# A change to a kernel

A Trainium2 kernel in raw Bass. Each change is traced through the code before it is run; then its result is given, and at the end why.

## The inputs

From the reference program:

~~~python
kernel_name = 'mk_early_fusion_d1_tok_img2048_r4_c209aa'
~~~

The reference program's inputs, by name, type and shape:

~~~text
x: float32 [8, 192, 64, 2]
txt: float32 [8, 128, 512]
L0_tok_log_dt: float32 [192]
L0_tok_B_ri: float32 [192, 64, 2]
L0_tok_inv_A_real: float32 [192, 64]
L0_tok_A_imag: float32 [192, 64]
L0_attn_Wq: float32 [512, 512]
L0_attn_Wk: float32 [512, 128]
L0_attn_Wv: float32 [512, 128]
L0_attn_Wo: float32 [512, 512]
L0_ffn_w1: float32 [2048, 512]
L0_ffn_b1: float32 [2048]
L0_ffn_w2: float32 [512, 2048]
L0_ffn_b2: float32 [512]
~~~

## The kernel

This version passes the check below. Parts that the changes do not touch are left out, as marked.

~~~python
from contextlib import ExitStack
import numpy as np
import concourse.bass as bass
from concourse import mybir
from concourse.alu_op_type import AluOpType as ALU
ACT = mybir.ActivationFunctionType
AX = mybir.AxisListType
F32 = mybir.dt.float32
BF16 = mybir.dt.bfloat16
P = 128
BATCH, TOK, TXT, D = 8, 192, 128, 512
SEQ = TOK + TXT
NS = 64
HEADS, KV, DK = 32, 8, 16
GQ = HEADS // KV
INNER = 2048
KC = D // P
# ... lines 18 to 30 left out
def spread(ap, axis, n):
    ap = ap.unsqueeze(axis)
    shape = list(ap.shape)
    shape[axis] = n
    return ap.to_broadcast(shape)
class Chain:
    def __init__(self, engine, sem, base=0):
        self.engine, self.sem, self.k, self.base = engine, sem, 0, base
# ... lines 39 to 57 left out
def state_space_tables(nc, env, x, log_dt, B_ri, inv_A, A_imag, masks_d, cols):
    colA, colA2, colB, colB2, colY1, colY2, C1, C2 = cols
    HN = 2 * NS
    with ExitStack() as ctx:
        sb = lambda n, s, d=F32: ctx.enter_context(nc.sbuf_tensor(n, s, d))
        sem = lambda n: ctx.enter_context(nc.semaphore(n))
# ... lines 64 to 85 left out
        S = lambda i: small[:, i, :]
# ... lines 87 to 113 left out
        def _(pool):
# ... lines 115 to 117 left out
            nc.gpsimd.tensor_copy(env["identb"][:, :], ident[:, :])
# ... lines 119 to 141 left out
        def _(dve):
# ... lines 143 to 261 left out
            twice = lambda ap: spread(kt(ap), 2, 2)
# ... lines 263 to 272 left out
            g_r, g_i = spread(S(GR), 1, LV), spread(S(GI), 1, LV)
# ... lines 274 to 308 left out
def state_space_rows(nc, env, cols, hrows):
# ... lines 310 to 312 left out
    with ExitStack() as ctx:
        sb = lambda n, s, d=F32: ctx.enter_context(nc.sbuf_tensor(n, s, d))
        sem = lambda n: ctx.enter_context(nc.semaphore(n))
# ... lines 316 to 323 left out
        def factors(pair, c):
            h = slice(c * HC, (c + 1) * HC)
            a, b = pair
            if a is C1 or a is C2:
                return (spread(a[:, :, h].rearrange("p k h -> p h k"), 3, LV),
                        spread(b[:, :, h].rearrange("p k h -> p h k"), 2, LV))
            return (spread(a[:, :, h].rearrange("p k h -> p h k"), 2, LV),
                    spread(b[:, :, h].rearrange("p k h -> p h k"), 3, LV))
# ... lines 332 to 403 left out
def batch_pairs(engine, body, count=BATCH):
    for slot in range(2):
        body(slot, 0, slot)
    with engine.Fori(1, count // 2) as i:
        for slot in range(2):
# ... lines 409 to 411 left out
        self.engine, self.sem, self.per = engine, sem, None
# ... lines 413 to 422 left out
def weights(nc, env, Wq, Wk, Wv, Wo, w1, b1, w2, b2, txt, hrows):
    with ExitStack() as ctx:
        sb = lambda n, s, d=F32: ctx.enter_context(nc.sbuf_tensor(n, s, d))
        sem = lambda n: ctx.enter_context(nc.semaphore(n))
# ... lines 427 to 433 left out
        identb = env["identb"]
# ... lines 435 to 453 left out
        def splits():
            for w, (src, n) in enumerate(((Wq, D), (Wk, KV * DK), (Wv, KV * DK), (Wo, D))):
# ... lines 456 to 472 left out
        def _(sp):
            for w, (src, n) in enumerate(((Wq, D), (Wk, KV * DK), (Wv, KV * DK), (Wo, D))):
# ... lines 475 to 524 left out
        def _(pe):
            for u in range(U):
# ... lines 527 to 529 left out
                for j in range(KC):
                    last = nc.tensor.transpose(psw[u % 4][:, j, :], wsign[:, u % RING, j * P:(j + 1) * P], identb[:, :])
# ... lines 532 to 535 left out
def project(nc, env, hrows, qscr, kscr):
    NT = 3
    with ExitStack() as ctx:
        sb = lambda n, s, d=F32: ctx.enter_context(nc.sbuf_tensor(n, s, d))
        sem = lambda n: ctx.enter_context(nc.semaphore(n))
# ... lines 541 to 596 left out
        def _(dve):
# ... lines 598 to 600 left out
            def body(n, i, slot):
# ... lines 602 to 620 left out
                for u in range(UN):
# ... lines 622 to 626 left out
                    E, O = psE[2 * b][0:r, 0:SEQ], psE[2 * b + 1][0:r, 0:SEQ]
# ... lines 628 to 630 left out
            batch_pairs(dve, body)
        @block.gpsimd
        def _(pool):
            pool.wait_ge(s_zc, 1)
            def body(n, i, slot):
                pool.wait_ge(s_ve, n + 1)
                nc.gpsimd.tensor_tensor(rstd[:, :], ve[:, :], half[:, :], ALU.pow).then_inc(s_rs, 1)
                for u in range(UN):
                    r = P if u < 2 else 64
                    b = (3 * slot + u) % 2
                    pool.wait_ge(s_m, 4 * (UN * n + u) + 4)
                    if not (isinstance(n, int) and n == 0 and u == 0):
                        pool.wait_ge(s_rl, UN * n + u)
                    nc.gpsimd.tensor_tensor(rot[0:r, 0, 0, :], m[0:r, b, 0, :], m[0:r, b, 1, :], ALU.subtract).then_inc(s_rot, 1)
                    nc.gpsimd.tensor_tensor(rot[0:r, 0, 1, :], m[0:r, b, 2, :], m[0:r, b, 3, :], ALU.add).then_inc(s_rot, 1)
                    pool.wait_ge(s_rh, UN * n + u + 1)
                    nc.gpsimd.tensor_tensor(parts[0:r, u % 2, 1], rot[0:r, 0], parts[0:r, u % 2, 0], ALU.subtract).then_inc(s_rl, 1)
            batch_pairs(pool, body)
        @block.scalar
        def _(act):
            def body(n, i, slot):
                for k in range(KC):
                    act.wait_ge(s_t, KC * n + k + 1)
                    if k == 0 and (not isinstance(n, int) or n >= 2):
                        act.wait_ge(s_qk, UN * (n - 1))
                        act.wait_ge(s_v, n - 1)
                    nc.scalar.copy(zh[:, slot, k, :], psT[k % 2][:, 0:SEQ]).then_inc(s_zh, 1)
                for u in range(UN):
                    r = P if u < 2 else 64
                    act.wait_ge(s_rot, 2 * (UN * n + u) + 2)
                    ps = u % 2
                    if not isinstance(n, int) or n >= 1 or u == 2:
                        act.wait_ge(s_st[ps], (128 * n if u == 0 else 64 * n if u == 1 else 128 * n + 64))
                    nc.scalar.copy(parts[0:r, ps, 0], rot[0:r, 0]).then_inc(s_rh, 1)
                act.wait_ge(s_v, n + 1)
                nc.scalar.copy(V[:, n], psV[:, 0:3 * P].rearrange("p (t g d) -> p t g d", t=3, g=KV)).then_inc(s_vout, 1)
            batch_pairs(act, body)
        @block.tensor
        def _(pe):
            def body(n, i, slot):
                pe.wait_ge(s_z, n + 1)
                for k in range(KC):
                    if not (isinstance(n, int) and n == 0 and k < 2):
                        pe.wait_ge(s_zl, KC * n + k - 1)
                    for t in range(NT):
                        r = P if t < 2 else 64
                        last = nc.tensor.transpose(psT[k % 2][:, t * P:t * P + r], Z[0:r, t, k * P:(k + 1) * P], ident[0:r, 0:r])
                    last.then_inc(s_t, 1)
                pe.wait_ge(s_zh, KC * n + KC)
                pe.wait_ge(s_zl, KC * n + KC)
                H, L = zh[:, slot], zl[:, slot]
                for u in range(UN):
                    r = P if u < 2 else 64
                    b = (3 * slot + u) % 2
                    if not (isinstance(n, int) and n == 0 and u < 2):
                        pe.wait_ge(s_m, 4 * (UN * n + u) - 4)
                    for eo in range(2):
                        w = (lambda t, k: t[:, k, u, eo, :]) if u < 2 else (lambda t, k: t[:, k, 0, eo, :])
                        wh, wl = (env["wqh"], env["wql"]) if u < 2 else (env["wkh"], env["wkl"])
                        for k in range(KC):
                            o = psE[2 * b + eo][0:r, 0:SEQ]
                            nc.tensor.matmul(o, w(wh, k), H[:, k, :], start=(k == 0), stop=False)
                            nc.tensor.matmul(o, w(wh, k), L[:, k, :], start=False, stop=False)
                            last = nc.tensor.matmul(o, w(wl, k), H[:, k, :], start=False, stop=(k == KC - 1))
                    last.then_inc(s_qk, 1)
                if not isinstance(n, int) or n >= 1:
                    pe.wait_ge(s_vout, n)
                for t, (r, p0) in enumerate(((P, 0), (P, 0), (64, 0), (64, 64))):
                    c = min(t, 2)
                    tok = slice(c * P, c * P + r)
                    o = psV[p0:p0 + r, c * P:c * P + P]
                    for k in range(KC):
                        nc.tensor.matmul(o, H[:, k, tok], env["wvh"][:, k, :], start=(k == 0), stop=False)
                        nc.tensor.matmul(o, H[:, k, tok], env["wvl"][:, k, :], start=False, stop=False)
                        last = nc.tensor.matmul(o, L[:, k, tok], env["wvh"][:, k, :], start=False, stop=(k == KC - 1))
                last.then_inc(s_v, 1)
            batch_pairs(pe, body)
def attention(nc, env, hrows, qscr, kscr, mscr, h1):
    NT = 3
    EXTRAS = (0, 0, 0, 0, 0, 2, 1, 2)
# ... lines 711 to 719 stand in the diff
        mx2 = sb("mx2", [P, HEADS // 2])
        mh = sb("mh", [P, 2, 2, HEADS], BF16)
        mh2 = sb("mh2", [P, 2, HEADS // 2], BF16)
        mT, mT2 = sb("mT", [2 * HEADS, 2 * P], BF16), sb("mT2", [HEADS, P], BF16)
        prob = sb("prob", [P, 2, GQ, 512])
        prob2 = sb("prob2", [P, 2, 8, 64])
        O = sb("O", [P, KV, NT * P])
        rinv = sb("rinv", [P, 2, NT, 16])
        keep = sb("keep", [P, 2])
        att = sb("att", [P, NT, D])
        ah, al = sb("ah", [P, KC, SEQ], BF16), sb("al", [P, KC, SEQ], BF16)
        psM = [ctx.enter_context(nc.psum_tensor(f"psM{i}", [P, 512], F32)) for i in range(2)]
        psS = [ctx.enter_context(nc.psum_tensor(f"psS{i}", [P, 2, 512], F32)) for i in range(2)]
        psP = ctx.enter_context(nc.psum_tensor("psP", [P, 8, 64], F32))
        psO = ctx.enter_context(nc.psum_tensor("psO", [P, 512], F32))
        V, ident, identb, hide, hide2, hideT, hideT2 = (env[n] for n in ("V", "ident", "identb", "hide", "hide2", "hideT", "hideT2"))
        s_zero, s_clear, s_ozero = [sem(f"s_stack_cleared{i}") for i in range(2)], sem("s_v_cleared"), sem("s_o_cleared")
        s_x = [sem(f"s_x2_{i}") for i in range(2)]
        s_wo, s_res = sem("s_wo"), sem("s_residual")
        s_in = [sem(f"s_in{i}") for i in range(2)]
        s_mrow = [sem(f"s_mrow{i}") for i in range(2)]
        s_mst, s_mt = sem("s_m_stored"), sem("s_m_turned")
        s_use, s_free = sem("s_small_bank_full"), sem("s_small_bank_free")
        s_kk, s_exp, s_k2, s_e2 = sem("s_scores"), sem("s_exp"), sem("s_scores2"), sem("s_exp2")
        s_pv, s_o = sem("s_pv"), sem("s_o_out")
        s_split, s_norm, s_ah, s_vn = sem("s_split_steps"), sem("s_norm_steps"), sem("s_ah"), sem("s_vn")
        s_hst = [sem(f"s_h1_stored{i}") for i in range(2)]
        block = ctx.enter_context(nc.Block())
        LOADS = 6
        def first(n, k=1):
            return isinstance(n, int) and n < k
        def over_batches(engine, body):
            for n in range(2):
                body(n, 0, n)
            with engine.Fori(1, BATCH // 2 - 1) as i:
                for slot in range(2):
                    body(2 * i + slot, i, slot)
            for n in range(BATCH - 2, BATCH):
                body(n, n // 2, n % 2)
        last = lambda n: isinstance(n, int) and n == BATCH - 1
        PRE, PER = 5 * KV + 1, 5 * KV + 1 + sum(EXTRAS) + 5
        def uses(n, j):
            return j if first(n, 0) else PRE + PER * n + j
        def maxima_at(n, g):
            return 5 * g if first(n, 0) else (0 if last(n) else 5 * g) + sum(EXTRAS[:g])
        def extras_at(n, g):
            return maxima_at(n, g) + (0 if last(n) else 5)
        def turn_at(n):
            return maxima_at(n, KV)
        def tail_at(n):
            return maxima_at(n, KV) + (0 if last(n) else 1)
        def output_use(n, half, t):
            return tail_at(n) + t if half else (extras_at(n, 5) + t if t < 2 else extras_at(n, 6))
        def back_use(n, k):
            return extras_at(n, 7) + k if k < 2 else tail_at(n) + NT + k - 2
        @block.sync
        def _(sp):
# ... lines 777 to 783 stand in the diff
                kv = kscr[n].rearrange("h r e p t -> (r e p) h t")
                for dst, src in ((q[0:32], qv), (q[32:48], qv[0:16]), (km[0:16], kv[0:16]), (km[16:48], kv),
                                 (ke[0:16], kv[0:16]), (ke[16:48], kv)):
                    sp.dma_start(dst, src).then_inc(s_in[slot], 16)
            def load_rows(n, i, slot):
                if not first(n, 2):
                    sp.wait_ge(s_hst[slot], 32 * i)
                sp.dma_start(X[:, slot, 0:2, :], hrows[n, 0:2 * P, :].rearrange("(t p) d -> p t d", p=P)).then_inc(s_x[slot], 16)
                sp.dma_start(X[0:64, slot, 2, :], hrows[n, 2 * P:SEQ, :]).then_inc(s_x[slot], 16)
            def rows(n, i, slot):
                sp.wait_ge(s_free, uses(n - 1, turn_at(n - 1) + 1))
                sp.dma_start(mscr[n].rearrange("r h t -> (r h) t")[:, 0:2 * P], mT[:, :]).then_inc(s_mst, 16)
                sp.dma_start(mscr[n].rearrange("r (g e) t -> (r g) e t", e=2)[:, :, 2 * P:SEQ],
                             mT2[:, :].rearrange("p (e t) -> p e t", e=2)).then_inc(s_mst, 16)
                sp.wait_ge(s_mst, 32 * n + 32)
                sp.dma_start(qs[slot][48:50], mscr[n]).then_inc(s_mrow[slot], 16)
            def store(n, i, slot):
                sp.wait_ge(s_res, NT * n + NT)
                sp.dma_start(h1[n, 0:2 * P, :].rearrange("(t p) d -> p t d", p=P), X[:, slot, 0:2, :]).then_inc(s_hst[slot], 16)
                sp.dma_start(h1[n, 2 * P:SEQ, :], X[0:64, slot, 2, :]).then_inc(s_hst[slot], 16)
            def around(n, i, slot):
                load(n + 2, i + 1, slot)
                rows(n + 1, i + slot, 1 - slot)
                store(n, i, slot)
                load_rows(n + 2, i + 1, slot)
            for slot in range(2):
                load(slot, 0, slot)
                load_rows(slot, 0, slot)
            rows(0, 0, 0)
            for slot in range(2):
                around(slot, 0, slot)
            with sp.Fori(1, BATCH // 2 - 1) as i:
                for slot in range(2):
                    around(2 * i + slot, i, slot)
            rows(BATCH - 1, BATCH // 2 - 1, 1)
            for slot in range(2):
                store(BATCH - 2 + slot, BATCH // 2 - 1, slot)
            for slot in range(2):
                sp.wait_ge(s_hst[slot], 32 * BATCH // 2)
# ... lines 823 to 829 stand in the diff
            nc.gpsimd.memset(Vn[:, :, 0:2, :, DK:2 * DK], 1.0).then_inc(s_clear, 1)
            nc.gpsimd.memset(Vn[:, :, 2:4, :, :], 0.0).then_inc(s_clear, 1)
            pool.wait_ge(s_clear, 3)
            nc.gpsimd.memset(Vn[0:64, :, 2, :, DK:2 * DK], 1.0).then_inc(s_clear, 1)
            nc.gpsimd.memset(Vn[64:P, :, 3, :, DK:2 * DK], 1.0).then_inc(s_clear, 1)
            nc.gpsimd.memset(keep[0:64, 0:1], 1.0).then_inc(s_clear, 1)
            nc.gpsimd.memset(keep[64:P, 1:2], 1.0).then_inc(s_clear, 1)
            pool.wait_ge(s_clear, 7)
        @block.tensor
        def _(pe):
            def bank(n, j, slot):
                if not (isinstance(n, int) and uses(n, j) < 2):
# ... lines 842 to 848 stand in the diff
                        nc.tensor.matmul(o[:, h * P:h * P + P], q[:, GQ * g + h, 0:P], k[:, g, 0:P], start=(h == 0), stop=False, skip_group_check=True)
                    nc.tensor.matmul(o[:, :].rearrange("p (h k) -> p h k", h=GQ), identb[:, :], spread(hide, 1, GQ), start=False, stop=True, skip_group_check=True).then_inc(s_use, 1)
                    return
                head = GQ * g + 2 * ((unit - 1) % 2)
                if unit < 3:
                    for h in range(2):
                        nc.tensor.matmul(o[:, h * 2 * P:(h + 1) * 2 * P], q[:, head + h, P:2 * P], k[:, g, 0:2 * P],
                                         start=(h == 0), stop=False, skip_group_check=True)
# ... lines 857 to 866 stand in the diff
                nc.tensor.transpose(o[0:HEADS, 2 * P:3 * P], mh2[:, :, :].rearrange("p r h -> p (r h)"), identb[:, :])
                for t in range(2):
                    last_mm = nc.tensor.transpose(o[0:2 * HEADS, t * P:(t + 1) * P], mh[:, t].rearrange("p r h -> p (r h)"), identb[:, :])
                last_mm.then_inc(s_use, 1)
            def turn_outputs(n, half, t, slot):
                pe.wait_ge(s_o, KV * n + 4 * half + 4)
                o = bank(n, output_use(n, half, t), slot)
                for c in range(4):
                    last_mm = nc.tensor.transpose(o[:, c * P:(c + 1) * P], O[:, 4 * half + c, t * P:(t + 1) * P], ident[:, :])
                last_mm.then_inc(s_use, 1)
            def turn_back(n, k, slot):
                pe.wait_ge(s_free, uses(n, output_use(n, k // 2, NT - 1)) + 1)
                o = bank(n, back_use(n, k), slot)
                for t in range(NT):
                    r = P if t < 2 else 64
                    last_mm = nc.tensor.transpose(o[:, t * P:t * P + r], att[0:r, t, k * P:(k + 1) * P], ident[0:r, 0:r])
                last_mm.then_inc(s_use, 1)
            def output_product(n, half):
                pe.wait_ge(s_free, uses(n, back_use(n, 2 * half + 1)) + 1)
                if half == 0:
                    pe.wait_ge(s_exp, 2 * KV * (n + 1))
                for t in range(NT):
                    r = P if t < 2 else 64
                    tok = slice(t * P, t * P + r)
                    o = psS[t // 2][0:r, t % 2, :]
                    for k in (2 * half, 2 * half + 1):
                        nc.tensor.matmul(o, ah[:, k, tok], env["woh"][:, k, :], start=(k == 0), stop=False)
                        nc.tensor.matmul(o, ah[:, k, tok], env["wol"][:, k, :], start=False, stop=False)
                        last_mm = nc.tensor.matmul(o, al[:, k, tok], env["woh"][:, k, :], start=False, stop=(k == KC - 1))
# ... lines 896 to 902 stand in the diff
                if g == 0 and not first(n):
                    pe.wait_ge(s_res, NT * n)
                for h in range(2):
                    o = psS[pair][:, h, :]
                    head = GQ * g + 2 * pair + h
                    nc.tensor.matmul(o[:, 0:SEQ], k[:, g, 0:P], q[:, head, :], start=True, stop=False, skip_group_check=True)
                    nc.tensor.matmul(o[:, SEQ:512], k[:, g, P:2 * P], q[:, head, P:SEQ], start=False, stop=False, skip_group_check=True)
                    for c in (0, SEQ):
# ... lines 911 to 925 stand in the diff
                    if not (first(n) and g == 0):
                        pe.wait_ge(s_o, KV * n + g)
                    pe.wait_ge(s_e2, 2 * n + g // 4 + 1)
                pe.wait_ge(s_exp, 2 * (KV * n + g) + pair + 1)
                for h in (2 * pair, 2 * pair + 1):
                    o = psO[32 * h:32 * h + 32, :]
                    p = prob[:, g % 2, h, :]
                    nc.tensor.matmul(o[:, 0:SEQ], Vn[:, n_slot, 0, g, :], p[:, 0:SEQ], start=True, stop=False, skip_group_check=True)
                    nc.tensor.matmul(o[:, P:SEQ], Vn[:, n_slot, 1, g, :], p[:, SEQ:512], start=False, stop=False, skip_group_check=True)
                    last_mm = nc.tensor.matmul(o[:, 2 * P:SEQ], Vn[:, n_slot, 2 + h % 2, g, :], prob2[:, g // 4, 2 * (g % 4) + h // 2, :],
                                               start=False, stop=True, skip_group_check=True)
                if pair:
                    last_mm.then_inc(s_pv, 1)
            def body(n, i, slot):
                pe.wait_ge(s_mrow[slot], 16 * i + 16)
                pe.wait_ge(s_vn, n + 1)
                if not last(n):
                    pe.wait_ge(s_in[1 - slot], 16 * LOADS * (i + 1 + slot))
                def maxima(g, *units):
                    if not last(n):
                        for unit in units:
                            maximum(n, g, unit, slot)
                for g in range(KV):
                    if g % 4 == 0:
                        scores2(n, g // 4, slot)
# ... lines 951 to 961 stand in the diff
                        turn_outputs(n, 0, 0, slot)
                        turn_outputs(n, 0, 1, slot)
                    if g == 6:
                        turn_outputs(n, 0, 2, slot)
                    if g == 7:
                        turn_back(n, 0, slot)
                        turn_back(n, 1, slot)
                for pair in range(2):
                    values(n, KV - 1, pair, slot)
                if not last(n):
                    turn_maxima(n, slot)
                for t in range(NT):
                    turn_outputs(n, 1, t, slot)
                output_product(n, 0)
                for k in (2, 3):
                    turn_back(n, k, slot)
                output_product(n, 1)
            pe.wait_ge(s_in[0], 16 * LOADS)
            for g in range(KV):
                for unit in range(5):
                    maximum(-1, g, unit, 1)
            turn_maxima(-1, 1)
            over_batches(pe, body)
        @block.scalar
        def _(act):
            def exps(n, g):
                for pair in range(2):
                    act.wait_ge(s_kk, 2 * (KV * n + g) + pair + 1)
                    if pair == 0 and not (first(n) and g < 2):
                        act.wait_ge(s_pv, KV * n + g - 1)
                    nc.scalar.activation(prob[:, g % 2, 2 * pair:2 * pair + 2, :], psS[pair][:, :, :], ACT.Exp, scale=DK ** -0.5).then_inc(s_exp, 1)
            def out(n, g):
                act.wait_ge(s_pv, KV * n + g + 1)
                nc.scalar.copy(O[:, g, 0:SEQ], psO[:, 0:SEQ]).then_inc(s_o, 1)
            def parts(n, k, slot):
                act.wait_ge(s_use, uses(n, back_use(n, k)) + 1)
                nc.scalar.copy(ah[:, k, :], psM[(1 + slot + back_use(n, k)) % 2][:, 0:SEQ]).then_inc(s_ah, 1)
            def body(n, i, slot):
                for g in range(KV):
                    if g % 4 == 0:
                        act.wait_ge(s_k2, 2 * n + g // 4 + 1)
                        if not first(n):
                            act.wait_ge(s_pv, KV * (n - 1) + g + 4)
                        nc.scalar.activation(prob2[:, g // 4], psP[:, :, :], ACT.Exp, scale=DK ** -0.5).then_inc(s_e2, 1)
                    exps(n, g)
                    if g:
                        out(n, g - 1)
                for k in range(2):
                    parts(n, k, slot)
                out(n, KV - 1)
                for k in (2, 3):
                    parts(n, k, slot)
            over_batches(act, body)
        @block.vector
        def _(dve):
            split, norm = Steps(dve, s_split), Steps(dve, s_norm)
            def bank(n, j, slot):
                dve.wait_ge(s_use, uses(n, j) + 1)
                return psM[(1 + slot + j) % 2]
            def maximum(n, g, unit, slot=1):
                o = bank(n, maxima_at(n, g) + unit, slot)
                h = GQ * g + 2 * ((unit - 1) % 2)
                if unit == 0:
                    to, of = mx[:, 0, GQ * g:GQ * g + GQ], o[:, :].rearrange("p (h k) -> p h k", h=GQ)
                elif unit < 3:
                    to, of = mx[:, 1, h:h + 2], o[:, :].rearrange("p (h k) -> p h k", h=2)
                else:
                    to, of = mx2[:, h // 2:h // 2 + 1], o[:, 0:SEQ]
                nc.vector.tensor_reduce(to, of, AX.X, ALU.max, negate=True).then_inc(s_free, 1)
            def split_maxima(n, slot=1):
                b = turn_at(n)
                split.begin(n + 1)
                dve.wait_ge(s_free, uses(n, b))
                split.link(nc.vector.tensor_copy(mh[:, :, 0, :], mx[:, :, :]))
                split.link(nc.vector.tensor_copy(mh2[:, 0, :], mx2[:, :]))
                split.wait()
                nc.vector.tensor_tensor(mh[:, :, 1, :], mx[:, :, :], mh[:, :, 0, :], ALU.subtract)
                nc.vector.tensor_tensor(mh2[:, 1, :], mx2[:, :], mh2[:, 0, :], ALU.subtract).then_inc(s_mt, 1)
                split.end()
                o = bank(n, b, slot)[:, :].bitcast(BF16)
                if not (isinstance(n, int) and n < 0):
                    dve.wait_ge(s_mst, 32 * (n + 1))
                nc.vector.tensor_copy(mT[:, :], o[0:2 * HEADS, 0:2 * P])
                nc.vector.tensor_copy(mT2[:, :], o[0:HEADS, 2 * P:3 * P]).then_inc(s_free, 1)
            def place_values(n, slot):
                if not first(n, 2):
                    dve.wait_ge(s_pv, KV * (n - 1))
                nc.vector.tensor_scalar(Vn[:, slot, 0:2, :, 0:DK], V[:, n, 0:2], 1.0, None, ALU.mult)
                for side in range(2):
                    v = nc.vector.tensor_scalar(Vn[:, slot, 2 + side, :, 0:DK], V[:, n, 2], keep[:, side:side + 1], None, ALU.mult)
                v.then_inc(s_vn, 1)
            def normalise(n, half, t, slot):
                r = P if t < 2 else 64
                o = bank(n, output_use(n, half, t), slot)[0:r, :].rearrange("p (h c) -> p h c", c=2 * DK)
                norm.link(nc.vector.reciprocal(rinv[0:r, half, t, :], o[:, :, DK]))
                norm.wait()
                nc.vector.tensor_tensor(att[0:r, t, 256 * half:256 * half + 256].rearrange("p (h d) -> p h d", d=DK),
                                        o[:, :, 0:DK], spread(rinv[0:r, half, t, :], 2, DK), ALU.mult).then_inc(s_free, 1)
            def low_part(n, k, slot):
                o = bank(n, back_use(n, k), slot)
                dve.wait_ge(s_ah, KC * n + k + 1)
                nc.vector.tensor_tensor(al[:, k, :], o[:, 0:SEQ], ah[:, k, :], ALU.subtract).then_inc(s_free, 1)
            def body(n, i, slot):
                norm.begin(n)
                for g in range(KV):
                    if not last(n):
                        for unit in range(5):
                            maximum(n, g, unit, slot)
                    if g == 5:
                        normalise(n, 0, 0, slot)
                        normalise(n, 0, 1, slot)
                    if g == 6:
                        normalise(n, 0, 2, slot)
                    if g == 7:
                        low_part(n, 0, slot)
                        low_part(n, 1, slot)
                if not last(n):
                    split_maxima(n, slot)
                    place_values(n + 1, 1 - slot)
                for t in range(NT):
                    normalise(n, 1, t, slot)
                norm.end()
                for k in (2, 3):
                    low_part(n, k, slot)
                dve.wait_ge(s_x[slot], 32 * i + 32)
                for t in range(NT):
# ... lines 1088 to 1096 stand in the diff
            split_maxima(-1)
            dve.wait_ge(s_clear, 7)
            place_values(0, 0)
            over_batches(dve, body)
def feed_forward(nc, env, h1, out):
    TILES = BATCH * SEQ // P
    Q4 = INNER // 512
    with ExitStack() as ctx:
        sb = lambda n, s, d=F32: ctx.enter_context(nc.sbuf_tensor(n, s, d))
        sem = lambda n: ctx.enter_context(nc.semaphore(n))
        H = sb("H", [P, 2, D])
        z, hb = sb("z3", [P, D]), sb("hb", [P, 2, D])
        gate = sb("gate3", [P, 1])
        stats, mv = sb("stats3", [P, 6]), sb("mv3", [P, 2])
        sc1, sc2 = sb("sc1", [P, 16]), sb("sc2", [P, 2, 16])
        sg1, sg2 = sb("sg1", [P, 2]), sb("sg2", [P, 2])
        az, ag, ss = sb("az", [P, 1]), sb("ag", [P, 2]), sb("ss", [P, 2])
        xq, gq = sb("xq", [P, 2, KC, P], BF16), sb("gq", [P, 2, IC, P], BF16)
        g = sb("g", [P, 2, INNER])
        junk = sb("junk", [P, INNER], BF16)
        y = sb("y", [P, 2, D])
        NUMBERS = (-0.5, -1.0, 1e-5, 1e-6, 1.0 / INNER, D ** -0.5, INNER ** -0.5)
        expo = sb("expo", [P, len(NUMBERS)])
        ROOT, INVERT, EPS_LN, EPS_RMS, PER_INNER, BY_D, BY_INNER = (expo[:, j:j + 1] for j in range(len(NUMBERS)))
        psX = ctx.enter_context(nc.psum_tensor("psX", [P, KC, P], F32))
        psH = [ctx.enter_context(nc.psum_tensor(f"psH{i}", [P, 512], F32)) for i in range(4)]
        psG = [ctx.enter_context(nc.psum_tensor(f"psG{i}", [P, KC, P], F32)) for i in range(2)]
        psY = ctx.enter_context(nc.psum_tensor("psY", [P, 512], F32))
        ident = env["ident"]
        s_h = [sem(f"s_h_in{i}") for i in range(2)]
        s_yst = [sem(f"s_y_stored{i}") for i in range(2)]
        s_c = sem("s_ffn_consts")
        s_d, s_p, s_p1, s_p2 = (sem(n) for n in ("s_ffn_dve_steps", "s_ffn_norm_steps", "s_ffn_scale1_steps", "s_ffn_scale2_steps"))
        (s_ve, s_rstd, s_az, s_sc1, s_q1, s_xt, s_xq, s_f1, s_pre, s_gelu, s_sq, s_ag, s_sc2, s_q2, s_gt, s_gq, s_f2, s_y, s_hb) = (
            sem(n) for n in ("s_ve3", "s_rstd3", "s_az", "s_scale1", "s_q1", "s_xt", "s_xq", "s_f1", "s_pre", "s_gelu", "s_sq", "s_ag",
                             "s_scale2", "s_q2", "s_gt", "s_gq", "s_f2", "s_y", "s_hb"))
        rows_in, rows_out = (t.rearrange("b s d -> (b s) d").rearrange("(n p) d -> n p d", p=P) for t in (h1, out))
        block = ctx.enter_context(nc.Block())
        first = lambda n, k=1: isinstance(n, int) and n < k
        def over_rounds(engine, body):
            def peeled(n):
                body(n, n // 2, n % 2, tuple(0 <= n + d < TILES for d in (2, 1, 0, -1)))
            for n in range(-2, 3):
                peeled(n)
            with engine.Fori(1, TILES // 2 - 2) as i:
                body(2 * i + 1, i, 1, (True,) * 4)
                body(2 * i + 2, i + 1, 0, (True,) * 4)
            for n in range(TILES - 3, TILES + 1):
                peeled(n)
        @block.sync
        def _(sp):
            def load(n, i, slot):
                if not first(n, 2):
                    sp.wait_ge(s_hb, n - 1)
                sp.dma_start(H[:, slot, :], rows_in[n]).then_inc(s_h[slot], 16)
            def body(n, i, slot, tiles):
                if tiles[3]:
                    sp.wait_ge(s_y, n)
                    sp.dma_start(rows_out[n - 1], y[:, 1 - slot, :]).then_inc(s_yst[1 - slot], 16)
                if tiles[0] and not (isinstance(n, int) and n == TILES - 3):
                    load(n + 3, i + 1 + slot, 1 - slot)
            load(0, 0, 0)
            over_rounds(sp, body)
            for slot in range(2):
                sp.wait_ge(s_yst[slot], 16 * TILES // 2)
        @block.vector
        def _(dve):
            ch = Steps(dve, s_d)
            for j, value in enumerate(NUMBERS):
                c = nc.vector.memset(expo[:, j:j + 1], value)
            c.then_inc(s_c, 1)
            def statistics(n, i, slot):
                ch.begin(n)
                dve.wait_ge(s_h[slot], 16 * i + 16)
                ch.link(nc.vector.bn_stats(stats[:, :], H[:, slot, :]))
                ch.wait()
                if not first(n):
                    dve.wait_ge(s_sc1, n)
                nc.vector.memset(gate[:, :], 0.0)
                nc.vector.bn_aggr(mv[:, :], stats[:, :]).then_inc(s_ve, 1)
# ... lines 1177 to 1343 left out
def build(nc, x, txt, log_dt, B_ri, inv_A, A_imag, Wq, Wk, Wv, Wo, w1, b1, w2, b2, rope, masks, out):
    hrows = nc.dram_tensor("hrows", (BATCH, SEQ, D), F32).ap()
    qscr = nc.dram_tensor("qscr", (BATCH, HEADS, 2, 2, DK // 2, SEQ), BF16).ap()
    kscr = nc.dram_tensor("kscr", (BATCH, KV, 2, 2, DK // 2, SEQ), BF16).ap()
    mscr = nc.dram_tensor("mscr", (BATCH, 2, HEADS, SEQ), BF16).ap()
    h1 = nc.dram_tensor("h1", (BATCH, SEQ, D), F32).ap()
    with ExitStack() as ctx:
        sb = lambda n, s, d=F32: ctx.enter_context(nc.sbuf_tensor(n, s, d))
        env = {"ident": sb("ident", [P, P]), "identb": sb("identb", [P, P], BF16)}
        env["masks"], maskb = sb("masks", [P, 3 * P]), sb("maskb", [P, 3 * P], BF16)
        env["maskb"] = maskb
        env["hide"], env["hide2"], env["hideT"], env["hideT2"] = maskb[:, 0:P], maskb[:, P:P + 64], maskb[:, P + 64:2 * P + 64], maskb[:, 2 * P + 64:3 * P]
# ... lines 1356 to 1364 left out
        for n in ("wvh", "wvl"):
            env[n] = sb(n, [P, KC, KV * DK], BF16)
# ... lines 1367 to 1374 left out
        with ExitStack() as c2:
            env["V"] = c2.enter_context(nc.sbuf_tensor("V", [P, BATCH, 3, KV, DK], F32))
# ... lines 1377 to 1400 left out
~~~

## The check

Each version is built for the chip and then run in the instruction-level simulator with its race detector on. The run must end, and the outputs must be finite and agree with the reference within bounds. A version can fail by a data race, a semaphore race, a deadlock, NaN or inf, wrong values, a read of memory that it has not written, or a refusal by the build. The simulator fills memory that was never written with NaN and refuses most reads of bytes that still belong to an earlier tile. The race detector takes semaphore waits and drains, with what follows from them, as order. Queue order serves between TensorE's matmuls and transposes, except in the row-tile case below; on another engine it does not order a compute instruction's write after an earlier compute instruction's read, whatever the distance. It also counts as data races, when nothing orders them, two engines on one PSUM bank and 32-partition quadrant, reads included; two matmuls from different row tiles of one tiling mode into one bank and quadrant; and two Pool instructions in which different Q7 cores both read or both write the same 16 partitions, the cores being counted from each operand's start partition. A wait on an engine's compute instruction covers its earlier compute instructions. Most reads of SBUF or PSUM bytes last written under another tensor's name are refused, padding included.

## Change 1, to the kernel above

~~~diff
--- before.py
+++ after.py
@@ -711,9 +711,9 @@
     with ExitStack() as ctx:
         sb = lambda n, s, d=F32: ctx.enter_context(nc.sbuf_tensor(n, s, d))
         sem = lambda n: ctx.enter_context(nc.semaphore(n))
-        qs = [sb(f"qs{i}", [P, HEADS, SEQ], BF16) for i in range(2)]
-        kmax = [sb(f"kmax{i}", [P, KV, SEQ], BF16) for i in range(2)]
-        kexp = [sb(f"kexp{i}", [P, KV, SEQ], BF16) for i in range(2)]
+        qs = [sb(f"qs{i}", [64, HEADS, SEQ], BF16) for i in range(2)]
+        kmax = [sb(f"kmax{i}", [64, KV, SEQ], BF16) for i in range(2)]
+        kexp = [sb(f"kexp{i}", [64, KV, SEQ], BF16) for i in range(2)]
         Vn = sb("Vn", [P, 2, 4, KV, 2 * DK])
         X = sb("X2", [P, 2, NT, D])
         mx = sb("mx", [P, 2, HEADS])
@@ -777,7 +777,7 @@
             def load(n, i, slot):
                 q, km, ke = qs[slot], kmax[slot], kexp[slot]
                 if first(n, 2):
-                    sp.wait_ge(s_zero[slot], 3)
+                    sp.wait_ge(s_zero[slot], 1)
                 else:
                     sp.wait_ge(s_kk, 2 * KV * (n - 1))
                 qv = qscr[n].rearrange("h r e p t -> (r e p) h t")
@@ -823,7 +823,7 @@
         @block.gpsimd
         def _(pool):
             for i in range(2):
-                nc.gpsimd.memset(kexp[i][:, :, :], 1.0).then_inc(s_zero[i], 1)
+                nc.gpsimd.memset(kexp[i][32:64, :, :], 1.0).then_inc(s_zero[i], 1)
             nc.gpsimd.memset(O[:, :, SEQ:NT * P], 0.0).then_inc(s_ozero, 1)
             nc.gpsimd.memset(keep[:, :], 0.0).then_inc(s_clear, 1)
             pool.wait_ge(s_ozero, 1)
@@ -842,7 +842,7 @@
                     pe.wait_ge(s_free, uses(n, j) - 1)
                 return psM[(1 + slot + j) % 2]
             def maximum(n, g, unit, slot):
-                q, k = qs[1 - slot], kmax[1 - slot]
+                q, k = qs[1 - slot][0:48], kmax[1 - slot][0:48]
                 o = bank(n, maxima_at(n, g) + unit, slot)
                 if unit == 0:
                     for h in range(GQ):
@@ -857,10 +857,11 @@
                     nc.tensor.matmul(o[:, :].rearrange("p (h k) -> p h k", h=2)[:, :, P:2 * P], identb[:, :],
                                      spread(hide, 1, 2), start=False, stop=True, skip_group_check=True).then_inc(s_use, 1)
                 else:
+                    nc.tensor.matmul(o[:, 2 * P:SEQ], identb[:, :], hide2, start=True, stop=False, skip_group_check=True)
                     for h in range(2):
-                        nc.tensor.matmul(o[64 * h:64 * h + 64, 0:SEQ], q[:, head + h, 2 * P:SEQ], k[:, g, :],
-                                         start=True, stop=False, skip_group_check=True)
-                    nc.tensor.matmul(o[:, 2 * P:SEQ], identb[:, :], hide2, start=False, stop=True, skip_group_check=True).then_inc(s_use, 1)
+                        last_mm = nc.tensor.matmul(o[64 * h:64 * h + 64, 0:SEQ], q[:, head + h, 2 * P:SEQ], k[:, g, :],
+                                                   start=False, stop=(h == 1), skip_group_check=True)
+                    last_mm.then_inc(s_use, 1)
             def turn_maxima(n, slot):
                 pe.wait_ge(s_mt, n + 2)
                 o = bank(n, turn_at(n), slot)[:, :].bitcast(BF16)
@@ -896,7 +897,7 @@
                     if half:
                         last_mm.then_inc(s_wo, 1)
             def scores(n, g, pair, slot):
-                q, k = qs[slot], kexp[slot]
+                q, k = qs[slot][0:50], kexp[slot][0:50]
                 u = 2 * (KV * n + g) + pair
                 if not (first(n) and g == 0):
                     pe.wait_ge(s_exp, u - 1)
@@ -911,15 +912,15 @@
                         last_mm = nc.tensor.matmul(o[:, c:c + P], identb[:, :], hideT, start=False, stop=(c > 0), skip_group_check=True)
                 last_mm.then_inc(s_kk, 1)
             def scores2(n, half, slot):
-                q, k = qs[slot], kexp[slot]
+                q, k = qs[slot][0:50], kexp[slot][0:50]
                 if not (first(n) and half == 0):
                     pe.wait_ge(s_e2, 2 * n + half)
+                nc.tensor.matmul(psP[:, :, :], identb[:, :], spread(hideT2, 1, 8), start=True, stop=False, skip_group_check=True)
                 for j in range(8):
                     for h in range(2):
                         head = 16 * half + 2 * j + h
-                        nc.tensor.matmul(psP[64 * h:64 * h + 64, j, :], k[:, head // GQ, 2 * P:SEQ], q[:, head, 2 * P:SEQ],
-                                         start=(j == 0), stop=False, skip_group_check=True)
-                last_mm = nc.tensor.matmul(psP[:, :, :], identb[:, :], spread(hideT2, 1, 8), start=False, stop=True, skip_group_check=True)
+                        last_mm = nc.tensor.matmul(psP[64 * h:64 * h + 64, j, :], k[:, head // GQ, 2 * P:SEQ], q[:, head, 2 * P:SEQ],
+                                                   start=False, stop=(j == 7), skip_group_check=True)
                 last_mm.then_inc(s_k2, 1)
             def values(n, g, pair, n_slot):
                 if pair == 0:
@@ -951,11 +952,9 @@
                     scores(n, g, 0, slot)
                     maxima(g, 0)
                     scores(n, g, 1, slot)
-                    maxima(g, 1)
+                    maxima(g, 1, 2)
                     if g:
                         values(n, g - 1, 0, slot)
-                    maxima(g, 2)
-                    if g:
                         values(n, g - 1, 1, slot)
                     maxima(g, 3, 4)
                     if g == 5:
@@ -1088,9 +1087,6 @@
                     r = P if t < 2 else 64
                     dve.wait_ge(s_wo, NT * n + t + 1)
                     nc.vector.tensor_tensor(X[0:r, slot, t, :], psS[t // 2][0:r, t % 2, :], X[0:r, slot, t, :], ALU.add).then_inc(s_res, 1)
-            for i in range(2):
-                nc.vector.memset(qs[i][:, :, :].bitcast(F32), 0.0).then_inc(s_zero[i], 1)
-                nc.vector.memset(kmax[i][:, :, :].bitcast(F32), 0.0).then_inc(s_zero[i], 1)
             for g in range(KV):
                 for unit in range(5):
                     maximum(-1, g, unit)
~~~

### Trace

**Step 1. The hunks.**
- H1: `qs`, `kmax`, `kexp` shrink from 128 to 64 partitions.
- H2: the first loads wait `s_zero[slot] >= 1` instead of 3.
- H3: the Pool memset of `kexp[i]` to 1.0 covers partitions 32:64.
- H4: `maximum` slices `q`, `k` to rows 0:48.
- H5: units 3 and 4 issue the `hide2` matmul first with `start=True`; two score matmuls follow into `psM`; `s_use` moves.
- H6: `scores` slices to rows 0:50 (`psS`, `s_kk`).
- H7: `scores2` slices to 0:50; the `hideT2` matmul goes first into `psP`; `s_k2` moves.
- H8: PE order of `maxima` and `values` changes.
- H9: the DVE memsets of `qs`, `kmax` go, with two increments of each `s_zero[i]`.

**Step 2. `s_zero` count (H2, H3, H9).** Each slot had three increments: one Pool, two DVE. One remains and `load` waits for 1 at n = 0, 1. No other wait stood in the removed block. The DMA `ke[16:48]` overlaps the memset at 32:48 and is issued after that wait, so the overwrite is ordered.

**Step 3. Are all rows that are read written?**
- `q[0:32]`, `q[32:48]`, `km[0:16]`, `km[16:48]`: rows 0:48, all that `maximum` reads, behind `s_in`.
- `qs[slot][48:50]`: written by `rows`; PE waits `s_mrow[slot] >= 16 * i + 16` before `scores`.
- `kexp` rows 0:48 by DMA, 48:50 by the memset; the order runs memset, `s_zero`, load, `s_in`, PE.
- Rows 50 and up held `q = 0` before and added nothing; `kmax` rows 48 and up were 0, so the maxima rows of `qs` never entered `maximum`. The values are unchanged by the slices.

Operands start at partition 0, the memset at 32; all are SBUF and bf16. SBUF use does not grow.

**Step 4. Neighbours of the Pool memset.** Both `kexp` memsets start at partition 32 and span 32:64, on different tensors; the next is `O[:, :, SEQ:NT * P]` from partition 0, with no wait between. Counted from each start partition, core 0 writes partitions 32:48 for `kexp`, while core 2 writes 32:48 for `O`. The check lists two Pool instructions in which different cores both write the same 16 partitions as a data race. The first Pool wait, `pool.wait_ge(s_ozero, 1)`, comes after `O` and `keep`. Before the change all these memsets started at 0, so the cores matched.

Does the passing code hold such a pair? `memset(Vn[0:64, :, 2, ...])` and `memset(Vn[64:P, :, 3, ...])` touch disjoint partitions. The next, `memset(keep[0:64, 0:1])`, is disjoint from `Vn[64:P]` and matches `Vn[0:64]`; `keep[64:P]` matches `Vn[64:P]`. Before the first memset from partition 64 stands `pool.wait_ge(s_clear, 3)`, which covers the earlier full-height memsets. The passing code thus keeps every such pair apart by a wait, even across tensors. The new pair `kexp[1][32:64]` and `O[:, ...]` has none: no wait on `s_zero` stands on the Pool queue. `keep[:, :]` forms the same pair. The Trainium skill, "GPSIMD Engine Reference", states that consecutive Pool instructions are no barrier between the Q7 cores, so queue order does not close it. This pair meets the listed race, at the first instructions of the attention block.

**Step 5. Written-bits in units 3 and 4 (H5).** By the Trainium skill, "PSUM — Partial Sum Buffer", a first matmul clears the bits of the whole bank on the quadrants it writes, and later ones add where set, overwrite where clear. The `hide2` matmul writes 128 partitions, columns 256:320, clearing all four quadrants. Then h = 0 writes partitions 0:64, columns 0:320: overwrite on 0:256, add on 256:320. h = 1 does likewise on 64:128. The sum equals the old one, and DVE reads `o[:, 0:SEQ]`, all written. `s_use` is still raised once per unit, on the last matmul.

**Step 6. `scores2` (H7).** `psP` is 8 × 64 × 4 = 2048 bytes, one bank. The mask matmul writes all of it with `start=True`, after `pe.wait_ge(s_e2, 2 * n + half)`: at n = 0, half 1 the value 1; at n = 7, half 1 the value 15, the previous Exp each time. The sixteen score matmuls add onto set bits. `stop=(j == 7)` falls on both halves, and `s_k2` rises once.

**Step 7. Row tiles.** The 48- and 50-row matmuls start at SBUF partition 0, as does `identb[:, :]` with 128 rows. Do two different row tiles of one mode write one bank? All start at row 0, so none lies in a second row tile; the h = 0 and h = 1 outputs are column tiles on disjoint quadrants. Queue order between TensorE instructions then serves.

**Step 8. Reordering (H8).** The uses of `psM` still run 0, 1, 2, 3, 4 per g, so `uses` and the bank `(1 + slot + j) % 2` agree with DVE. At n = 0: `uses(0, 7) = 41 + 7 = 48` for g = 1, unit 2; PE waits `s_free >= 47`, raised by DVE after use 46, whose `s_use` PE raised earlier. DVE's `maximum` waits on `s_use` alone. At g = 6 unit 2 follows the `normalise` calls of g = 5, whose `turn_outputs` are already issued. `values(n, g - 1, 0)` waits on `s_exp` and `s_o`, from ACT work that depends only on earlier PE instructions. At n = 7 `maxima` is empty. No cycle arises.

**Step 9. Reloads.** `load(n + 2)` waits `s_kk >= 16 * (n + 1)`, the last `scores` of batch n, covering every PE read of that slot's `qs` and `kexp`; the reads by `maximum` belong to batch n − 1. The first `rows(0)` writes `qs[0][48:50]`, disjoint from the loads at 0:48, and no memset precedes it there any more.

**Step 10. Forecast.** Counts, written rows, PSUM bits and PE order close. One fault stays open: the `kexp[i][32:64]` memsets and the following `O` memset write partitions 32:64 from different Q7 cores, as the check counts them, with no wait between. It lies in one queue, holds on every schedule, and comes at the start of `attention`, after the build. The expected result is a data race.

Verdict before the run: it fails with a data race (chance of passing: 14 in 100).

### Result

The version failed with a data race.

~~~text
RaceCondition: Serialization hazard (Pool instruction with Q7 core 0 writing SBUF partitions 32-47 then Pool instruction with Q7 core 2 writing SBUF partitions 32-47): the earlier instruction is Pool instruction #149 and engine Pool is only synchronized with Pool instructions through #147 when the current instruction issues; two Q7 cores both reading, or both writing, the same 16 SBUF partitions at the same time can corrupt data and hang the Pool engine (seen on trn2 hardware). Make the Pool engine wait for the earlier instruction's completion before it issues the current one.
Earlier instruction:
I-3964 :  PL Memset out=[dt.bfloat16@kexp1_set+81920:[[2560, 32], [1, 2560]]] mode=Const constant=16256  update:S[s_stack_cleared1]++1
Current instruction:
I-3965 :  PL Memset out=[dt.float32@O_set+320:[[3072, 128], [384, 8], [1, 64]]] mode=Const constant=0  update:S[s_o_cleared]++1
~~~

## Why change 1 failed

Another version passed the same check. Against the failing version:

~~~diff
--- before.py
+++ after.py
@@ -824,6 +824,7 @@
         def _(pool):
             for i in range(2):
                 nc.gpsimd.memset(kexp[i][32:64, :, :], 1.0).then_inc(s_zero[i], 1)
+            pool.wait_ge(s_zero[1], 1)
             nc.gpsimd.memset(O[:, :, SEQ:NT * P], 0.0).then_inc(s_ozero, 1)
             nc.gpsimd.memset(keep[:, :], 0.0).then_inc(s_clear, 1)
             pool.wait_ge(s_ozero, 1)
~~~

The change turned the Pool memset into `nc.gpsimd.memset(kexp[i][32:64, :, :], 1.0)`, which starts at partition 32. The next Pool instruction, `nc.gpsimd.memset(O[:, :, SEQ:NT * P], 0.0)`, starts at partition 0, and no wait stands between them. The deciding rule comes from the check's terms and the message: cores are counted from each operand's start partition, 16 partitions each, and two cores may not write the same 16 partitions unordered, whatever the tensors. I-3964 (`kexp1`) writes partitions 32-47 through core 0; I-3965 (`O`) writes them through core 32 / 16 = 2. In the passing kernel both memsets started at partition 0, so the cores matched.

The repair adds `pool.wait_ge(s_zero[1], 1)` before the `O` memset. I-3964 alone raises that semaphore, and the wait covers the earlier `kexp[0]` memset, so it is a true completion order, not a silencer.

The message says such a pair can corrupt data and hang the Pool engine, seen on trn2 hardware. The Trainium skill, "GPSIMD Engine Reference", agrees that consecutive Pool instructions are no barrier between cores. This kernel was not run on a chip.

The trace in hindsight. The forecast was right. Step 4 decided it: it named `kexp[1][32:64]` against `O`, core 0 against core 2 on partitions 32:48, the pair the message reports, and used `pool.wait_ge(s_clear, 3)` to explain the passing code's memsets from partition 64. On recount, `uses(0, 7)` = 41 + 51 × 0 + 7 = 48, `psP` is 2048 bytes, and the `s_e2` waits are 1 and 15. The second pair it named, with `keep[:, :]`, is ordered in the passing version by the same wait. That version's simulator pass bears out steps 2, 3 and 5 to 9, including the row-tile doubt of step 7, for the checker only.

To carry over. When a change gives a Pool instruction a start partition other than that of its Pool neighbours, map cores from each start partition and check that a completion wait or a drain stands between any two that write the same 16 partitions through different cores, even on different tensors.
